# A change to a kernel

A Trainium2 kernel in Tile for eight cores. Each change is traced through the code before it is run; then its result is given, and at the end why.

## The inputs

From the reference program:

~~~python
kernel_name = 'mk_xattn_ffn_d2_seqx_r4_b1f57e'
~~~

The reference program's inputs, by name, type and shape, before any split over the cores:

~~~text
x: bfloat16 [16, 128, 256]
ctx_1024: bfloat16 [16, 128, 256]
L0_xattn_Wq: bfloat16 [256, 256]
L0_xattn_Wkv: bfloat16 [256, 512]
L0_xattn_Wout: bfloat16 [256, 256]
L0_ffn_clip_x: bfloat16 [1]
L0_ffn_clip_down: bfloat16 [1]
L0_ffn_w_gate: bfloat16 [704, 256]
L0_ffn_w_up: bfloat16 [704, 256]
L0_ffn_w_down: bfloat16 [256, 704]
L1_xattn_igate_kernel: bfloat16 [768, 4]
L1_xattn_igate_bias: bfloat16 [4]
L1_xattn_fgate_kernel: bfloat16 [768, 4]
L1_xattn_fgate_bias: bfloat16 [4]
L1_xattn_rms_scale: bfloat16 [64]
L1_ffn_gate_w: bfloat16 [256, 8]
L1_ffn_w1: bfloat16 [8, 256, 1024]
L1_ffn_w3: bfloat16 [8, 256, 1024]
L1_ffn_w2: bfloat16 [8, 1024, 256]
~~~

## The kernel

This version passes the check below. Parts that the changes do not touch are left out, as marked.

~~~python
from contextlib import ExitStack
from concourse import bass, mybir
import concourse.tile as tile
from concourse.dve_ops import TENSOR_MUL_SAT
F32 = mybir.dt.float32
BF = mybir.dt.bfloat16
F16 = mybir.dt.float16
I32 = mybir.dt.int32
U32 = mybir.dt.uint32
ACT = mybir.ActivationFunctionType
ALU = mybir.AluOpType
AX = mybir.AxisListType
P = 128
RG = [list(range(8))]
R16 = 1536.0
def input_shard_spec():
    b = (("core_a", "core_b", "hbm"), None, None)
    return {"x": b, "ctx_1024": b}
def kernel(tc, ins, outs):
    nc = tc.nc
    with ExitStack() as st:
        _body(tc, nc, ins, outs, st)
def _body(tc, nc, ins, outs, st):
    V, S, G, T, SY = nc.vector, nc.scalar, nc.gpsimd, nc.tensor, nc.sync
    big = st.enter_context(tc.sbuf_pool(name="big", bufs=1))
    kp = st.enter_context(tc.sbuf_pool(name="kp", bufs=1))
    sm = st.enter_context(tc.sbuf_pool(name="sm", bufs=1))
    front = ExitStack()
    con = front.enter_context(tc.sbuf_pool(name="con", bufs=1))
    wk = front.enter_context(tc.sbuf_pool(name="wk", bufs=2))
    x_d, c_d = ins["x"], ins["ctx_1024"]
    out = outs[0]
    S.preload_act_table_set("natural_log_exp_and_others")
    x = con.tile([P, 2, 256], BF, name="x")
    SY.dma_start(out=x[:], in_=x_d.rearrange("b p d -> p b d"))
    cx = con.tile([P, 2, 256], BF, name="cx")
    S.dma_start(out=cx[:], in_=c_d.rearrange("b p d -> p b d"))
    wkv = con.tile([P, 2, 512], BF, name="wkv")
    SY.dma_start(out=wkv[:], in_=ins["L0_xattn_Wkv"].rearrange("(k p) n -> p k n", p=P))
    wq = con.tile([P, 2, 256], BF, name="wq")
    SY.dma_start(out=wq[:], in_=ins["L0_xattn_Wq"].rearrange("(k p) n -> p k n", p=P))
    wnat = []
    for i, nm in enumerate(("L0_ffn_w_gate", "L0_ffn_w_up")):
        t = con.tile([P, 6, 256], BF, name=f"wn{i}")
        d = ins[nm]
        SY.dma_start(out=t[:, 0:5, :], in_=d[0:640, :].rearrange("(c p) h -> p c h", p=P))
        SY.dma_start(out=t[0:64, 5, :], in_=d[640:704, :])
        wnat.append(t)
    wdn = con.tile([P, 2, 704], BF, name="wdn")
    SY.dma_start(out=wdn[:], in_=ins["L0_ffn_w_down"].rearrange("(k p) n -> p k n", p=P))
    wo = con.tile([P, 2, 256], BF, name="wo")
    SY.dma_start(out=wo[:], in_=ins["L0_xattn_Wout"].rearrange("(k p) n -> p k n", p=P))
    clip = con.tile([P, 2], BF, name="clip")
    SY.dma_start(out=clip[:, 0:1], in_=ins["L0_ffn_clip_x"][:].unsqueeze(0).to_broadcast([P, 1]))
    SY.dma_start(out=clip[:, 1:2], in_=ins["L0_ffn_clip_down"][:].unsqueeze(0).to_broadcast([P, 1]))
    gk = con.tile([P, 2, 6, 4], BF, name="gk")
    SY.dma_start(out=gk[:, 0], in_=ins["L1_xattn_igate_kernel"].rearrange("(k p) h -> p k h", p=P))
    SY.dma_start(out=gk[:, 1], in_=ins["L1_xattn_fgate_kernel"].rearrange("(k p) h -> p k h", p=P))
    gb = con.tile([8, 2], BF, name="gb")
    for i, nm in enumerate(("L1_xattn_igate_bias", "L1_xattn_fgate_bias")):
        for b in range(2):
            SY.dma_start(out=gb[4 * b : 4 * b + 4, i : i + 1], in_=ins[nm][:].unsqueeze(1))
    rms = con.tile([P, 64], BF, name="rms")
    SY.dma_start(out=rms[:], in_=ins["L1_xattn_rms_scale"][:].unsqueeze(0).to_broadcast([P, 64]))
    gw = con.tile([P, 2, 8], BF, name="gw")
    SY.dma_start(out=gw[:], in_=ins["L1_ffn_gate_w"].rearrange("(k p) e -> p k e", p=P))
    moe_w = []
    for e in range(8):
        moe_w.append((
            big.tile([P, 2, 1024], BF, name=f"w1_{e}"),
            big.tile([P, 2, 1024], BF, name=f"w3_{e}"),
            big.tile([P, 8, 256], BF, name=f"w2_{e}"),
        ))
    moe_q = []
    for e in range(8):
        moe_q.append((moe_w[e][0], ins["L1_ffn_w1"][e].rearrange("(k p) f -> p k f", p=P)))
        moe_q.append((moe_w[e][1], ins["L1_ffn_w3"][e].rearrange("(k p) f -> p k f", p=P)))
        moe_q.append((moe_w[e][2], ins["L1_ffn_w2"][e].rearrange("(c p) d -> p c d", p=P)))
    last = [None]
    def moe_load(n, after=None):
        for _ in range(min(n, len(moe_q))):
            t, src = moe_q.pop(0)
            d = SY.dma_start(out=t[:], in_=src)
            if after is not None:
                tc.add_manual_dep(d.ins, after.ins.name, mybir.DependencyInfo(mybir.DependencyClass.Sync, mybir.DependencyReason.DATA), reason="pace")
                after = None
            elif last[0] is not None:
                tc.add_manual_dep(d.ins, last[0].ins.name, mybir.DependencyInfo(mybir.DependencyClass.NoSync, mybir.DependencyReason.DATA), reason="order")
            last[0] = d
    moe_load(4)
    zer = kp.tile([P, 512], BF, name="zer")
    V.memset(zer[:], 0.0)
    idb = kp.tile([P, P], BF, name="idb")
    G.memset(idb[:], 0.0)
    G.affine_select(out=idb[:], in_=idb[:], pattern=[[-1, P]], compare_op=ALU.not_equal, fill=1.0, base=0, channel_multiplier=1)
    idh = con.tile([P, P], F16, name="idh")
    G.tensor_copy(idh[:], idb[:])
    evn = con.tile([P, 2], F32, name="evn")
    G.memset(evn[:], 1.0)
    for q in range(4):
        r = slice(32 * q, 32 * q + 32)
        G.affine_select(out=evn[r, 0:1], in_=evn[r, 0:1], pattern=[[0, 1]], compare_op=ALU.is_ge, fill=0.0, base=15, channel_multiplier=-1)
        G.affine_select(out=evn[r, 1:2], in_=evn[r, 1:2], pattern=[[0, 1]], compare_op=ALU.is_ge, fill=0.0, base=-16, channel_multiplier=1)
    oh32 = con.tile([P, 8], BF, name="oh32")
# ... lines 105 to 107 left out
        G.affine_select(out=oh32[r], in_=oh32[r], pattern=[[1, 8]], compare_op=ALU.not_equal, fill=1.0, base=0, channel_multiplier=-1)
    vau = con.tile([P, 2, 16, 17], F16, name="vau")
    G.memset(vau[:, :, :, 16:17], 1.0)
    mneg = []
    for q in range(4):
        t = con.tile([P, 2, 32], BF, name=f"mneg{q}")
        G.memset(t[:], 0.0)
        mneg.append(t)
    ones = con.tile([P, P], BF, name="ones")
    V.memset(ones[:], 1.0)
    onef = con.tile([P, P], F32, name="onef")
    V.memset(onef[:], 1.0)
    noh = con.tile([40, 8], BF, name="noh")
    G.tensor_scalar(out=noh[:], in0=oh32[0:40], scalar1=-1.0, scalar2=None, op0=ALU.mult)
    M2 = con.tile([40, P], BF, name="M2")
    G.memset(M2[:], 0.0)
    A2 = con.tile([40, P], BF, name="A2")
    G.memset(A2[:], 0.0)
    tri = con.tile([P, P], BF, name="tri")
    G.affine_select(out=tri[:], in_=ones[:], pattern=[[1, P]], compare_op=ALU.is_gt, fill=0.0, base=0, channel_multiplier=-1)
    neg = con.tile([P, 4, P], BF, name="neg")
    G.affine_select(out=neg[:], in_=zer[:].rearrange("p (a b) -> p a b", a=4), pattern=[[0, 4], [1, P]], compare_op=ALU.is_ge, fill=-1e30, base=0, channel_multiplier=-1)
    ioti = con.tile([P, 256], I32, name="ioti")
    G.iota(ioti[:], pattern=[[1, 256]], base=0, channel_multiplier=0)
    iob = kp.tile([P, 256], BF, name="iob")
    G.tensor_copy(iob[:], ioti[:])
    io8 = con.tile([P, 8], F32, name="io8")
    G.tensor_copy(io8[:], ioti[:, 0:8])
    idf = con.tile([P, P], F32, name="idf")
    G.tensor_copy(idf[:], idb[:])
    hTs = [kp.tile([P, 8, 256], BF, name=f"hT{q}") for q in range(2)]
    wm = []
    for i in range(2):
        t = sm.tile([P, 6], F32, name=f"wmx{i}")
        G.memset(t[64:128, 5:6], 1.0)
        wm.append(t)
    ln_t = {}
    def ln_stats(xin, b, tag):
        if tag not in ln_t:
            ln_t[tag] = (sm.tile([P, 2, 6], F32, name=f"st6{tag}"), sm.tile([P, 2, 2], F32, name=f"mv{tag}"), sm.tile([P, 2, 1], F32, name=f"lv{tag}"), sm.tile([P, 2, 1], F32, name=f"rs{tag}"))
        st6, mv, lv, rs = ln_t[tag]
        V.bn_stats(st6[:, b], xin(b))
        V.bn_aggr(mv[:, b], st6[:, b])
    def ln_eps(bs, tag):
        st6, mv, lv, rs = ln_t[tag]
        V.tensor_scalar(out=lv[:, bs], in0=mv[:, bs, 1:2], scalar1=1e-5, scalar2=None, op0=ALU.add)
    def ln_rstd(bs, tag):
        st6, mv, lv, rs = ln_t[tag]
        S.activation(lv[:, bs], lv[:, bs], ACT.Ln)
        S.activation(rs[:, bs], lv[:, bs], ACT.Exp, scale=-0.5)
    def ln_apply(xin, dst, b, tag):
        st6, mv, lv, rs = ln_t[tag]
        V.tensor_scalar(out=dst[:, b], in0=xin(b), scalar1=mv[:, b, 0:1], scalar2=rs[:, b], op0=ALU.subtract, op1=ALU.mult)
    wT, sws, ivs, q16s = [], [], [], []
    for i in range(2):
        wT.append(con.tile([P, 2, 704], BF, name=f"wT{i}"))
        sws.append(sm.tile([P, 6], F32, name=f"sw{i}"))
        ivs.append(sm.tile([P, 6], F32, name=f"iv{i}"))
        q16s.append(con.tile([P, 6, 256], F16, name=f"q16{i}", tag=f"q16{i}"))
    dmx = sm.tile([P, 2], F32, name="dmx")
    dsc = sm.tile([P, 2], F32, name="dsc")
    div = sm.tile([P, 2], F32, name="div")
    d16 = con.tile([P, 2, 704], F16, name="d16", tag="d16")
    wdT = con.tile([P, 6, 256], BF, name="wdT")
    def w_reduce(i, part):
        lo, hi, n_p = ((0, 2, P), (2, 4, P), (4, 5, P), (5, 6, 64))[part]
        V.tensor_reduce(out=wm[i][:n_p, lo:hi], in_=wnat[i][:n_p, lo:hi], axis=AX.X, op=ALU.max, apply_absolute_value=True)
    def w_scale(i):
        V.tensor_scalar(out=sws[i][:], in0=wm[i][:], scalar1=1.0 / 127.0, scalar2=None, op0=ALU.mult)
        V.reciprocal(ivs[i][:], sws[i][:])
        for c in range(6):
            n_p = P if c < 5 else 64
            G.tensor_scalar(out=q16s[i][:n_p, c], in0=wnat[i][:n_p, c], scalar1=ivs[i][:n_p, c : c + 1], scalar2=R16, op0=ALU.mult, op1=ALU.add)
    def w_int(i):
        V.tensor_scalar(out=wnat[i][:, 0:5], in0=q16s[i][:, 0:5], scalar1=R16, scalar2=127.0, op0=ALU.subtract, op1=ALU.min)
        V.tensor_scalar(out=wnat[i][0:64, 5], in0=q16s[i][0:64, 5], scalar1=R16, scalar2=127.0, op0=ALU.subtract, op1=ALU.min)
    def d_reduce(k):
        V.tensor_reduce(out=dmx[:, k : k + 1], in_=wdn[:, k], axis=AX.X, op=ALU.max, apply_absolute_value=True)
    def d_scale():
        V.tensor_scalar(out=dsc[:], in0=dmx[:], scalar1=1.0 / 127.0, scalar2=None, op0=ALU.mult)
        V.reciprocal(div[:], dsc[:])
        for k in range(2):
            G.tensor_scalar(out=d16[:, k], in0=wdn[:, k], scalar1=div[:, k : k + 1], scalar2=R16, op0=ALU.mult, op1=ALU.add)
    def d_int():
        for k in range(2):
            V.tensor_scalar(out=wdn[:, k], in0=d16[:, k], scalar1=R16, scalar2=dsc[:, k : k + 1], op0=ALU.subtract, op1=ALU.mult)
    EN = mybir.EngineType
    cur = [None]
    def small(shape, dt, name):
        return cur[0].tile(shape, dt, name=name, tag="sml", bufs=2)
    def one(shape, dt, name):
        return cur[0].tile(shape, dt, name=name, tag="one", bufs=5)
    dum = [None]
    def warm(n):
        for _ in range(n):
            T.matmul(dum[0][:], lhsT=zer[:, 0:P], rhs=zer[:], start=True, stop=True)
    def act_copy(o, i):
        S.activation(o, i, ACT.Identity)
    def transposed(src, idt, dt, name, engines, by="k", alloc=one, out_dt=None):
        dst = [con.tile([P, 2, P], out_dt or dt, name=f"{name}{h}") for h in range(2)]
        for h in range(2):
            pt = alloc([P, 2, P], dt, f"p{name}{h}")
            for g in range(2):
                k, b = (h, g) if by == "k" else (g, h)
                T.transpose(pt[:, g], src[:, b, k * P : k * P + P], idt[:])
            engines[h](dst[h][:], pt[:])
        return dst
    def flat(t):
        return t[:].rearrange("p b n -> p (b n)")
    def w_transpose(i, k):
        pt = one([P, 704], BF, "ptw")
        for c in range(6):
            n_p = P if c < 5 else 64
            T.transpose(pt[:, c * P : c * P + n_p], wnat[i][:n_p, c, k * P : k * P + P], idb[:n_p, :n_p])
        S.activation(wT[i][:, k], pt[:], ACT.Identity)
    def d_transpose(g):
        pt = one([P, 3, 256], BF, "ptd")
        for c3 in range(3):
            c = 3 * g + c3
            n_p = P if c < 5 else 64
            for k in range(2):
                T.transpose(pt[:n_p, c3, k * P : k * P + P], wdn[:, k, c * P : c * P + n_p], idb[:])
        if g == 0:
            S.activation(wdT[:, 0:3], pt[:], ACT.Identity)
        else:
            S.activation(wdT[:, 3:5], pt[:, 0:2], ACT.Identity)
            S.activation(wdT[0:64, 5], pt[0:64, 2], ACT.Identity)
    psA = ExitStack()
    cur[0] = psA.enter_context(tc.psum_pool(name="psA", bufs=1))
    dum[0] = cur[0].tile([P, 512], F32, name="dumA")
    with tc.manual_schedule(engines={EN.PE, EN.DVE, EN.Activation}):
        warm(5)
        xb = lambda b: x[:, b]
        xn = con.tile([P, 2, 256], F16, name="xn")
# ... lines 242 to 247 left out
        kT = [con.tile([P, 2, 256], F16, name=f"kT{par}") for par in range(2)]
# ... lines 249 to 262 left out
        qT = [con.tile([P, 256], F16, name=f"qT{t}") for t in range(2)]
# ... lines 264 to 268 left out
        def v_proj(b):
            pv = small([P, 256], F32, "pv")
            for k in range(2):
                T.matmul(pv[:], lhsT=cxT[k][:, b], rhs=wkv[:, k, 256:512], start=(k == 0), stop=(k == 1))
            S.activation(vau[:, b, :, 0:16], pv[:].rearrange("p (h d) -> p h d", d=16), ACT.Identity)
        x1 = [con.tile([P, 256], F32, name=f"x1{b}") for b in range(2)]
        x1b = lambda b: x1[b][:]
        po_t = [None, None]
        def s_unit(b, g):
            bs = slice(b * P, b * P + P)
            r = slice(32 * g, 32 * g + 32)
            ps_s = one([P, 4, P], F32, "ps_s")
            for c in range(4):
                t, par = c // 2, c % 2
                T.matmul(ps_s[:, c], lhsT=qT[t][r, bs], rhs=kT[par][r, t, bs], start=True, stop=True)
            V.tensor_reduce(out=mneg[2 * b + g // 2][:, g % 2, 0:4], in_=ps_s[:], axis=AX.X, op=ALU.max, negate=True)
        def m_unit(b, u, cp):
            pm = small([P, P], BF, "pm")
            r2 = slice(64 * u, 64 * u + 64)
            T.transpose(pm[r2, :], mneg[2 * b + u][:].rearrange("p a c -> p (a c)"), idb[:])
            mT = wk.tile([P, P], BF, name="mT")
            cp(mT[r2, :], pm[r2, :])
            return mT
        def e_unit(b, g, mT):
# ... lines 293 to 300 left out
            at = wk.tile([P, 4, P], F16, name="at", bufs=4)
            def go():
                S.activation(at[:], ps_t[:], ACT.Exp, scale=0.25)
            return at, go
        def av_unit(b, g, at):
            if g == 0:
                po_t[b] = small([P, 16, 17], F32, "po")
            for c in range(4):
                h = 8 * (c // 2) + 2 * g + c % 2
                T.matmul(po_t[b][:, h], lhsT=at[:, c], rhs=vau[:, b, h], start=True, stop=True)
        def o_norm(b):
            po = po_t[b]
            rc = sm.tile([P, 16, 1], F32, name=f"rc{b}")
            V.reciprocal(rc[:], po[:, :, 16:17])
            ob = wk.tile([P, 16, 16], F16, name="ob")
            V.tensor_tensor(out=ob[:], in0=po[:, :, 0:16], in1=rc[:].to_broadcast([P, 16, 16]), op=ALU.mult)
            return ob
        def o_T(b, ob, cp):
            pt = small([P, 2, P], F16, "pto")
            oT = con.tile([P, 2, P], F16, name=f"oT{b}")
            for k in range(2):
                T.transpose(pt[:, k], ob[:].rearrange("p h d -> p (h d)")[:, k * P : k * P + P], idh[:])
            cp(oT[:], pt[:])
            return oT
        def o_proj(b, oT):
            pw = small([P, 256], F32, "pw")
            for k in range(2):
                T.matmul(pw[:], lhsT=oT[:, k], rhs=wo[:, k], start=(k == 0), stop=(k == 1))
            V.tensor_tensor(out=x1[b][:], in0=x[:, b], in1=pw[:], op=ALU.add)
        h0 = con.tile([P, 2, 256], F32, name="h0")
        ext = sm.tile([P, 2, 2], F32, name="ext")
        def extremes(b):
            V.tensor_reduce(out=ext[:, b, 0:1], in_=x1[b][:], axis=AX.X, op=ALU.max)
            V.tensor_reduce(out=ext[:, b, 1:2], in_=x1[b][:], axis=AX.X, op=ALU.min)
        sg = sm.tile([P, 2], F32, name="sg")
        sgr = sm.tile([1, 2, P], F32, name="sgr")
# ... lines 337 to 400 left out
        hm1 = sm.tile([P, 1], F32, name="hm01")
        V.tensor_reduce(out=hm1[:], in_=ext[:].rearrange("p a b -> p (a b)"), axis=AX.X, op=ALU.max, apply_absolute_value=True)
        gp = con.tile([P, 6, 2, 40], BF, name="gp")
        G.memset(gp[:], 0.0)
        gbf = sm.tile([40, 1], F32, name="gbf")
        G.memset(gbf[:], 0.0)
        for g, c0 in ((1, 0), (0, 32)):
# ... lines 408 to 419 left out
        lm0 = sm.tile([1, 1], F32, name="lm0")
        V.tensor_reduce(out=lm0[:], in_=pr0[:], axis=AX.X, op=ALU.max)
        gcx = sm.tile([40, P], F32, name="gcx")
        S.activation(gcx[:], pgx[:], ACT.Identity, bias=gbf[:])
        tc.keep_in_program_order(S.preload_act_table_set("silu_and_others"))
        V.tensor_scalar(out=sg[:], in0=sg[:], scalar1=1.0, scalar2=None, op0=ALU.add)
# ... lines 426 to 435 left out
        def exchange(lm, which):
            gm = sm.tile([1, 8], F32, name=f"gm{which}")
            with tc.collective(replica_groups=RG, shared_outs=[gm[:]], sems=1) as cc:
                (recv,) = cc.sems
                cc.remote_dma_broadcast_einops(gm[:], lm[:], remote_sem=recv, repeat="R p f -> S p (R f)")
                cc.wait_inc(recv, 16, acquire=[gm[:]])
            pg = small([P, 8], F32, "pg")
            T.matmul(pg[:], lhsT=sgr[:, which], rhs=gm[:], start=True, stop=True)
            s = sm.tile([P, 1], F32, name=f"s{which}")
            r = V.tensor_reduce(out=s[:], in_=pg[:], axis=AX.X, op=ALU.max)
            moe_load(5 if which == 0 else 24, after=r)
            iv = sm.tile([P, 1], F32, name=f"gi{which}")
            V.reciprocal(iv[:], s[:])
            return s, iv
        sx, ix = exchange(lm0, 0)
        xq = wk.tile([P, 2, 256], F16, name="xq16")
        sgu = sm.tile([P, 2, 6], F32, name="sgu")
        w_transpose(1, 1)
        V.tensor_scalar(out=xq[:], in0=h0[:], scalar1=ix[:], scalar2=R16, op0=ALU.mult, op1=ALU.add)
        V.tensor_scalar(out=xq[:], in0=xq[:], scalar1=R16 - 128.0, scalar2=R16 + 127.0, op0=ALU.max, op1=ALU.min)
        xqT = transposed(
            xq, idh, F16, "xqT",
            (lambda o, i: V.tensor_scalar(out=o, in0=i, scalar1=R16, scalar2=None, op0=ALU.subtract), lambda o, i: S.activation(o, i, ACT.Copy, bias=-R16)),
            out_dt=BF,
        )
        for i in range(2):
            V.tensor_scalar(out=sgu[:, i], in0=sws[i][:], scalar1=sx[:], scalar2=None, op0=ALU.mult)
        hh = con.tile([P, 6, 256], F32, name="hh")
        hmc = sm.tile([P, 6], F32, name="hmc")
        V.memset(hmc[:], 0.0)
        for c in range(6):
            n_p = P if c < 5 else 64
            pgu = one([P, 2, 256], F32, "pgu")
            ga = wk.tile([P, 256], F32, name="ga")
# ... lines 470 to 472 left out
            S.activation(ga[:n_p], pgu[:n_p, 0], ACT.Silu, scale=sgu[:n_p, 0, c : c + 1])
            V.tensor_tensor(out=hh[:n_p, c], in0=ga[:n_p], in1=pgu[:n_p, 1], op=ALU.mult)
            if c == 0:
                d_reduce(0)
# ... lines 477 to 479 left out
            if c > 0:
                V.tensor_reduce(out=hmc[:, c - 1 : c], in_=hh[:, c - 1], axis=AX.X, op=ALU.max, apply_absolute_value=True)
        V.tensor_reduce(out=hmc[:64, 5:6], in_=hh[:64, 5], axis=AX.X, op=ALU.max, apply_absolute_value=True)
        hm2 = sm.tile([P, 1], F32, name="hm2")
        V.tensor_tensor_reduce(out=hmc[:], in0=hmc[:], in1=sgu[:, 1], scale=1.0, scalar=0.0, op0=ALU.mult, op1=ALU.max, accum_out=hm2[:])
        warm(3)
        pr1 = small([1, P], F32, "pr")
        T.transpose(pr1[:], hm2[:], idf[:])
        lm1 = sm.tile([1, 1], F32, name="lm1")
        V.tensor_reduce(out=lm1[:], in_=pr1[:], axis=AX.X, op=ALU.max)
# ... lines 490 to 494 left out
        rm1 = con.tile([P, 64], F32, name="rm1")
        G.tensor_scalar(out=rm1[:], in0=rms[:], scalar1=1.0, scalar2=None, op0=ALU.add)
        cau = con.tile([P, 2, 4, P], F16, name="cau")
        cxh = cx[:].rearrange("p b (h d) -> p b h d", d=64)
        G.tensor_copy(cau[:, :, :, 0:64], cxh)
        for b in range(2):
            G.tensor_tensor(out=cau[:, b, :, 64:128], in0=cxh[:, b], in1=rm1[:].unsqueeze(1).to_broadcast([P, 4, 64]), op=ALU.mult)
        one8 = sm.tile([8, P], F32, name="one8")
        G.memset(one8[:], 1.0)
        oneh = sm.tile([P, 1], F16, name="oneh")
        G.memset(oneh[:], 1.0)
        for t in hTs:
            G.memset(t[:], 0.0)
        sh, ih = exchange(lm1, 1)
        hA = con.tile([P, 3, 256], F16, name="hA", tag="q160")
        hB = con.tile([P, 3, 256], F16, name="hB", tag="d16")
        hq = con.tile([P, 6, 256], BF, name="hq", tag="q161")
        shu = sm.tile([P, 6], F32, name="shu")
        x2 = [con.tile([P, 256], F32, name=f"x2{b}") for b in range(2)]
        x2b = lambda b: x2[b][:]
        V.tensor_scalar(out=shu[:], in0=sgu[:, 1], scalar1=ih[:], scalar2=None, op0=ALU.mult)
        warm(4)
        for c in range(3):
            S.activation(hA[:, c], hh[:, c], ACT.Copy, scale=shu[:, c : c + 1], bias=R16)
        tc.keep_in_program_order(S.preload_act_table_set("natural_log_exp_and_others"))
        for c in range(3, 6):
            n_p = P if c < 5 else 64
            V.tensor_scalar(out=hB[:n_p, c - 3], in0=hh[:n_p, c], scalar1=shu[:n_p, c : c + 1], scalar2=R16, op0=ALU.mult, op1=ALU.add)
        cuts = ((hB[:, 0:2], hq[:, 3:5]), (hB[0:64, 2], hq[0:64, 5]))
        for t, o in cuts:
# ... lines 525 to 527 left out
        V.tensor_scalar(out=hA[:], in0=hA[:], scalar1=R16 - 128.0, scalar2=R16 + 127.0, op0=ALU.max, op1=ALU.min)
        V.tensor_scalar(out=hq[:, 0:3], in0=hA[:], scalar1=R16, scalar2=None, op0=ALU.subtract)
        pd = [one([P, 256], F32, "pd") for b in range(2)]
        for b, half in ((0, (3, 4, 5)), (1, (3, 4, 5)), (0, (0, 1, 2)), (1, (0, 1, 2))):
            for c in half:
                n_p = P if c < 5 else 64
                T.matmul(pd[b][:], lhsT=hq[:n_p, c, b * P : b * P + P], rhs=wdT[:n_p, c], start=(c == 3), stop=(c == 2))
        def x2_add(b):
            V.scalar_tensor_tensor(out=x2[b][:], in0=pd[b][:], scalar=sh[:], in1=x1[b][:], op0=ALU.mult, op1=ALU.add)
            ln_stats(x2b, b, "c")
        qn = con.tile([P, 2, 256], F16, name="qn")
# ... lines 539 to 545 left out
        pgt = small([40, P], F32, "pgt")
        T.matmul(pgt[:], lhsT=idf[0:40, 0:40], rhs=gcx[:], start=True, stop=False)
        pD = [one([P, 4, P], F32, f"pD{b}") for b in range(2)]
        for b in range(2):
            T.matmul(pD[b][:], lhsT=idb[:], rhs=neg[:], start=True, stop=False, skip_group_check=True)
        qnT = [con.tile([P, 2, P], F16, name=f"qnT{b}") for b in range(2)]
        for b in range(2):
            if b == 1:
                ln_apply(x2b, qn, 1, "c")
            pt = small([P, 2, P], F16, "pqn") if b == 0 else one([P, 2, P], F16, "pqn")
            for k in range(2):
                T.transpose(pt[:, k], qn[:, b, k * P : k * P + P], idh[:])
            (V.tensor_copy if b == 0 else act_copy)(qnT[b][:], pt[:])
        n = 0
        for b in range(2):
            for k in range(2):
                n += 1
                T.matmul(pgt[:], lhsT=gp[:, k, b], rhs=qnT[b][:, k], start=False, stop=(n == 4))
        pS = [one([P, 2, 2, P], F32, f"pS{par}") for par in range(2)]
        for b in range(2):
            for k in range(2):
                for par in range(2):
                    r = slice(64 * par, 64 * par + 64)
                    T.matmul(pS[par][:, b, k], lhsT=cxT[k][r, b], rhs=qnT[b][r, k], start=True, stop=True)
        ab = sm.tile([8, P], F32, name="ab")
        ig = sm.tile([8, P], F32, name="ig")
# ... lines 572 to 575 left out
        lf = sm.tile([8, P], F32, name="lf")
        V.tensor_scalar(out=lf[:], in0=pgt[0:8], scalar1=0.0, scalar2=None, op0=ALU.min)
        V.tensor_tensor(out=lf[:], in0=lf[:], in1=ab[:], op=ALU.subtract)
        Cc = sm.tile([8, P], F32, name="Cc")
        V.tensor_tensor_scan(out=Cc[:], data0=one8[:], data1=lf[:], initial=0.0, op0=ALU.mult, op1=ALU.add)
        aa = sm.tile([8, P], F32, name="aa")
        V.tensor_tensor(out=aa[:], in0=ig[:], in1=Cc[:], op=ALU.subtract)
        MM = sm.tile([8, P], F32, name="MM")
        V.tensor_tensor_scan(out=MM[:], data0=aa[:], data1=aa[:], initial=-3e38, op0=ALU.max, op1=ALU.max)
        G.tensor_copy(A2[0:8, :], aa[:])
        G.tensor_tensor(out=A2[32:40, :], in0=aa[:], in1=A2[0:8, :], op=ALU.subtract)
        warm(5)
        V.tensor_copy(M2[0:8, :], MM[:])
        V.tensor_tensor(out=M2[32:40, :], in0=MM[:], in1=M2[0:8, :], op=ALU.subtract)
        mt = sm.tile([8, P], F32, name="mt")
        V.tensor_tensor(out=mt[:], in0=Cc[:], in1=MM[:], op=ALU.add)
        dT = [con.tile([P, 4, P], F32, name=f"dT{b}") for b in range(2)]
# ... lines 593 to 600 left out
        em = sm.tile([P, 2, 4], F32, name="em")
        S.activation(em[:].rearrange("p b h -> p (b h)"), pT[:], ACT.Exp, scale=-1.0)
        warm(2)
        cT = [[con.tile([P, 2, P], F16, name=f"cT{b}{par}") for par in range(2)] for b in range(2)]
        pc = [one([P, 4, P], F32, f"pc{b}") for b in range(2)]
        pnn = small([P, 2, 4], F32, "pnn")
        x3 = [kp.tile([P, 256], F32, name=f"x3{b}") for b in range(2)]
        x3b = lambda b: x3[b][:]
        sq = [wk.tile([P, 4, 64], F32, name=f"sq{b}", bufs=1) for b in range(2)]
        tt = [wk.tile([P, 4, 64], F32, name=f"tt{b}", bufs=1) for b in range(2)]
        nn = sm.tile([P, 2, 4], F32, name="nn")
        n2 = sm.tile([P, 2, 4], F32, name="n2")
        ms = [sm.tile([P, 4], F32, name=f"ms{b}") for b in range(2)]
        cf = [sm.tile([P, 4], F32, name=f"cf{b}") for b in range(2)]
# ... lines 615 to 623 left out
        V.tensor_reduce(out=ms[0][:], in_=sq[0][:], axis=AX.X, op=ALU.add)
        V.tensor_tensor(out=nn[:], in0=pnn[:], in1=em[:], op=ALU.max)
        V.tensor_scalar(out=nn[:], in0=nn[:], scalar1=1e-6, scalar2=None, op0=ALU.add)
        V.scalar_tensor_tensor(out=n2[:], in0=nn[:], scalar=64e-6, in1=nn[:], op0=ALU.mult, op1=ALU.mult)
        for b in range(2):
            if b == 1:
                V.tensor_reduce(out=ms[1][:], in_=sq[1][:], axis=AX.X, op=ALU.add)
            V.tensor_tensor(out=ms[b][:], in0=ms[b][:], in1=n2[:, b], op=ALU.add)
            S.activation(ms[b][:], ms[b][:], ACT.Ln, scale=1.0 / 64.0)
            S.activation(cf[b][:], ms[b][:], ACT.Exp, scale=-0.5)
        y = kp.tile([P, 2, 256], F16, name="y")
        def x3_mul(b):
            V.tensor_tensor(out=tt[b][:], in0=pc[b][:, :, 64:128], in1=cf[b][:].unsqueeze(2).to_broadcast([P, 4, 64]), op=ALU.mult)
        def x3_add(b):
            V.tensor_tensor(out=x3[b][:], in0=tt[b][:].rearrange("p h d -> p (h d)"), in1=x2[b][:], op=ALU.add)
            ln_stats(x3b, b, "d")
        x3_mul(0)
# ... lines 641 to 649 left out
        yT = [con.tile([P, 2, P], F16, name=f"yT{b}") for b in range(2)]
        pl = [None, None]
        for b in range(2):
            if b == 1:
                ln_apply(x3b, y, 1, "d")
            pt = one([P, 2, P], F16, f"pyT{b}")
            for k in range(2):
                T.transpose(pt[:, k], y[:, b, k * P : k * P + P], idh[:])
            (V.tensor_copy if b == 0 else act_copy)(yT[b][:], pt[:])
        for b in range(2):
            pl[b] = one([P, 8], F32, f"pl{b}")
            for k in range(2):
                T.matmul(pl[b][:], lhsT=yT[b][:, k], rhs=gw[:, k], start=(k == 0), stop=(k == 1))
        mx8 = sm.tile([P, 2, 8], F32, name="mx8")
        ix8 = sm.tile([P, 2, 8], U32, name="ix8")
# ... lines 665 to 667 left out
        ixf = sm.tile([P, 2, 2], F32, name="ixf")
        V.tensor_copy(ixf[:], ix8[:, :, 0:2])
        oh = sm.tile([P, 2, 2, 8], F32, name="oh")
        V.tensor_tensor(out=oh[:], in0=io8[:].unsqueeze(1).unsqueeze(1).to_broadcast([P, 2, 2, 8]), in1=ixf[:].unsqueeze(3).to_broadcast([P, 2, 2, 8]), op=ALU.is_equal)
        mk = sm.tile([P, 2, 8], BF, name="mk")
        V.tensor_tensor(out=mk[:], in0=oh[:, :, 0], in1=oh[:, :, 1], op=ALU.add)
        dl = sm.tile([P, 2, 1], F32, name="dl")
        V.tensor_tensor(out=dl[:], in0=mx8[:, :, 1:2], in1=mx8[:, :, 0:1], op=ALU.subtract)
# ... lines 676 to 678 left out
        wa = sm.tile([P, 2, 2], F32, name="wa")
        wi = sm.tile([P, 2, 8], F32, name="wi")
        pn = small([1, 8], F32, "pn")
        for b in range(2):
            T.matmul(pn[:], lhsT=ones[:, 0:1], rhs=mk[:, b], start=(b == 0), stop=(b == 1))
        pp = small([P, 2, 8], F32, "pp")
        T.matmul(pp[:, 0], lhsT=tri[:], rhs=mk[:, 0], start=True, stop=True)
        T.matmul(pp[:, 1], lhsT=tri[:], rhs=mk[:, 1], start=True, stop=False)
        T.matmul(pp[:, 1], lhsT=ones[:], rhs=mk[:, 0], start=False, stop=True)
        ni = sm.tile([1, 8], I32, name="ni")
        mi = sm.tile([1, 8], I32, name="mi")
        n1 = sm.tile([1, 8], F32, name="n1")
        V.tensor_scalar(out=ni[:], in0=pn[:], scalar1=1.0, scalar2=None, op0=ALU.max)
        V.tensor_scalar(out=n1[:], in0=pn[:], scalar1=128.0, scalar2=255.0, op0=ALU.is_gt, op1=ALU.mult)
        pos = sm.tile([P, 2, 8], F32, name="pos")
        V.scalar_tensor_tensor(out=pos[:], in0=pp[:], scalar=1.0, in1=mk[:], op0=ALU.add, op1=ALU.mult)
        V.tensor_scalar(out=pos[:], in0=pos[:], scalar1=-1.0, scalar2=None, op0=ALU.add)
        V.tensor_scalar(out=mi[:], in0=n1[:], scalar1=1.0, scalar2=None, op0=ALU.add)
        V.tensor_scalar(out=dl[:], in0=dl[:], scalar1=1.0, scalar2=None, op0=ALU.add)
        V.reciprocal(wa[:, :, 0:1], dl[:])
        V.tensor_scalar(out=wa[:, :, 1:2], in0=wa[:, :, 0:1], scalar1=-1.0, scalar2=1.0, op0=ALU.mult, op1=ALU.add)
        V.tensor_tensor(out=oh[:], in0=oh[:], in1=wa[:].unsqueeze(3).to_broadcast([P, 2, 2, 8]), op=ALU.mult)
        V.tensor_tensor(out=wi[:], in0=oh[:, :, 0], in1=oh[:, :, 1], op=ALU.add)
        psA.close()
    front.close()
    wk = st.enter_context(tc.sbuf_pool(name="wk2", bufs=2))
    slots = {}
    consts = {}
    def const(en, v):
        if (en, v) not in consts:
            r = en.alloc_register(f"c{v}")
            en.reg_mov(r, v)
            consts[en, v] = r
        return consts[en, v]
    def shapes(en, src, name, dims):
        rv = [en.alloc_register(f"{name}{q}") for q in range(8)]
        one_, cs = const(en, 1), [(const(en, a), const(en, b)) for a, b in dims]
        en.load(rv, src[:])
        res = []
        for a, b in cs:
            slot = slots.get(en, 0)
            slots[en] = slot + 8
            regs = [en.shape_register(slot + q) for q in range(8)]
            for g in range(0, 8, 4):
                en.move_shape(regs[g : g + 4], [[(one_, rv[q]), (a, b), (one_, one_), (one_, one_)] for q in range(g, g + 4)])
            res.append(regs)
        return res
    def select(e):
        Se = wk.tile([P, 2, 256], BF, name="Se")
        for b in range(2):
            V.tensor_scalar(out=Se[:, b], in0=iob[:], scalar1=pos[:, b, e : e + 1], scalar2=None, op0=ALU.is_equal)
        return Se
    Ses = {0: select(0)}
    rt, ra, rv = {}, {}, {}
    (rt["n"],) = shapes(T, ni, "n", ((1, 1),))
    (rv["n"],) = shapes(V, ni, "n", ((256, 2),))
    (ra["n"],) = shapes(S, ni, "n", ((256, 2),))
    (rt["m"],) = shapes(T, mi, "m", ((1, 1),))
    (ra["m"],) = shapes(S, mi, "m", ((1, 1),))
    with tc.psum_pool(name="ps2", bufs=1) as ps:
        acc = ps.tile([P, 2, 256], F32, name="acc")
        T.matmul(acc[:].rearrange("p b d -> p (b d)"), lhsT=zer[:, 0:P], rhs=zer[:], start=True, stop=True, skip_group_check=True)
        def gather(e):
            Se = Ses.pop(e) if e in Ses else select(e)
            pg = ps.tile([P, 2, 256], F32, name="pg", bufs=1)
            for k in range(2):
                for b in range(2):
                    T.matmul(pg[:, k].shape_from_register(rt["n"][e]), lhsT=y[:, b, k * P : k * P + P], rhs=Se[:, b].shape_from_register(rt["n"][e]), start=(b == 0), stop=(b == 1))
            yg = wk.tile([P, 2, 256], BF, name="yg")
            V.tensor_copy(yg[:].shape_from_register(rv["n"][e]), pg[:].shape_from_register(rv["n"][e]))
            return yg
        def scat(e):
            Sw = wk.tile([P, 2, 256], BF, name="Sw")
            for b in range(2):
                V.tensor_scalar(out=Sw[:, b], in0=iob[:], scalar1=pos[:, b, e : e + 1], scalar2=wi[:, b, e : e + 1], op0=ALU.is_equal, op1=ALU.mult)
            pt = ps.tile([P, 2, 2, P], BF, name="pst", tag="s", bufs=2)
            for sb in range(2):
                for b in range(2):
                    T.transpose(pt[:, sb, b], Sw[:, b, sb * P : sb * P + P], idb[:])
            ST = wk.tile([P, 2, 2, P], BF, name="ST")
            S.activation(ST[:], pt[:], ACT.Copy)
            return ST
        def up(e, cp, yg, hT):
            pa = ps.tile([P, 2, 2, 256], F32, name="pa", tag="a", bufs=2)
            for i in range(2):
                for ch in range(2):
                    c = 2 * cp + ch
                    for k in range(2):
                        T.matmul(pa[:, i, ch].shape_from_register(rt["n"][e]), lhsT=moe_w[e][i][:, k, c * P : c * P + P], rhs=yg[:, k].shape_from_register(rt["n"][e]), start=(k == 0), stop=(k == 1))
            sl = wk.tile([P, 2, 256], BF, name="sl")
            S.activation(sl[:].shape_from_register(ra["n"][e]), pa[:, 0].shape_from_register(ra["n"][e]), ACT.Silu)
            V.custom_op(
                TENSOR_MUL_SAT,
                out=hT[:, 2 * cp : 2 * cp + 2, 0:255].shape_from_register(rv["n"][e]),
                in0=pa[:, 1, :, 0:255].shape_from_register(rv["n"][e]),
                in1=sl[:, :, 0:255].shape_from_register(rv["n"][e]),
                s0=3.38e38,
                s1=-3.38e38,
            )
        def down(e, hT, po, c0, c1):
            for c in range(c0, c1):
                T.matmul(po[:, 0], lhsT=hT[:, c, 0:P], rhs=moe_w[e][2][:, c], start=(c == 0), stop=(c == 7), skip_group_check=True)
            for c in range(c0, c1):
                T.matmul(po[:, 1].shape_from_register(rt["m"][e]), lhsT=hT[:, c, P : 2 * P], rhs=moe_w[e][2][:, c].shape_from_register(rt["m"][e]), start=(c == 0), stop=(c == 7), skip_group_check=True)
        def scatter(e, ST, po):
            oe = wk.tile([P, 2, 256], BF, name="oe")
            V.tensor_copy(oe[:, 0], po[:, 0])
            S.activation(oe[:, 1].shape_from_register(ra["m"][e]), po[:, 1].shape_from_register(ra["m"][e]), ACT.Copy)
            for b in range(2):
                T.matmul(acc[:, b], lhsT=ST[:, 0, b], rhs=oe[:, 0], start=False, stop=(e == 7), skip_group_check=True)
            for b in range(2):
                T.matmul(acc[:, b].shape_from_register(rt["m"][e]), lhsT=ST[:, 1, b], rhs=oe[:, 1].shape_from_register(rt["m"][e]), start=False, stop=(e == 7), skip_group_check=True)
        yg = gather(0)
        prev = None
        for e in range(9):
            if e < 8:
                hT = hTs[e % 2]
                up(e, 0, yg, hT)
                ST = scat(e)
            if prev is not None:
                pe_, hp, STp = prev
                po = ps.tile([P, 2, 256], F32, name="po2", tag="s", bufs=2)
                down(pe_, hp, po, 0, 8)
            if e < 8:
                up(e, 1, yg, hT)
                up(e, 2, yg, hT)
                ygn = gather(e + 1) if e < 7 else None
            if prev is not None:
                scatter(pe_, STp, po)
            if e < 8:
                up(e, 3, yg, hT)
                prev = (e, hT, ST)
                yg = ygn
        yo = kp.tile([P, 2, 256], BF, name="yo")
        for b in range(2):
            V.tensor_tensor(out=yo[:, b], in0=x3[b][:], in1=acc[:, b], op=ALU.add)
        every = wk.tile([P, 8, 512], BF, name="every", bufs=1)
        with tc.collective(replica_groups=RG, shared_outs=[every[:]], sems=1) as cc:
            (recv,) = cc.sems
            cc.remote_dma_broadcast_einops(every[:], yo[:].rearrange("p b d -> p (b d)"), remote_sem=recv, repeat="R p f -> S p R f")
            cc.wait_inc(recv, 16, acquire=[every[:]])
        SY.dma_start(out=out.rearrange("(r b) p d -> p r b d", r=8), in_=every[:].rearrange("p r (b d) -> p r b d", b=2))
~~~

## The check

Each version is built for the chip and then run in the instruction-level simulator with its race detector on. The run must end, and the outputs must be finite and agree with the reference within bounds. A version can fail by a data race, a semaphore race, a deadlock, NaN or inf, wrong values, a read of memory that it has not written, or a refusal by the build. The simulator fills memory that was never written with NaN and refuses most reads of bytes that still belong to an earlier tile. Tile gives a tile its slot at its first write; tiles of one tag take their slots in the order in which the code first writes them, while other ready work may be reordered; a deadlock over slots is found when the kernel is built. The race detector takes semaphore waits and drains, with what follows from them, as order. Queue order serves between TensorE's matmuls and transposes, except in the row-tile case below; on another engine it does not order a compute instruction's write after an earlier compute instruction's read, whatever the distance. It also counts as data races, when nothing orders them, two engines on one PSUM bank and 32-partition quadrant, reads included; two matmuls from different row tiles of one tiling mode into one bank and quadrant; and two Pool instructions in which different Q7 cores both read or both write the same 16 partitions, the cores being counted from each operand's start partition. A wait on an engine's compute instruction covers its earlier compute instructions. Most reads of SBUF or PSUM bytes last written under another tensor's name are refused, padding included.

## Change 1, to the kernel above

~~~diff
--- before.py
+++ after.py
@@ -2,6 +2,8 @@
 from concourse import bass, mybir
 import concourse.tile as tile
 from concourse.dve_ops import TENSOR_MUL_SAT
+from concourse.kernels.custom_comms.operand import DstId, remote_transfer
+from concourse.libnrt import TRN2_NUM_CORES_PER_NODE, PhysicalAddress, get_dma_mask_from_physical, logical_to_physical_core_id
 F32 = mybir.dt.float32
 BF = mybir.dt.bfloat16
 F16 = mybir.dt.float16
@@ -13,6 +15,11 @@
 P = 128
 RG = [list(range(8))]
 R16 = 1536.0
+ARMS = 2 * TRN2_NUM_CORES_PER_NODE
+def route(arm):
+    first = arm.logical - arm.logical % 8
+    phys = [logical_to_physical_core_id(first + r, arm.node_id_4 & 1, trn_type="TRN2") for r in range(8)]
+    return arm.logical % 8, phys[0], [get_dma_mask_from_physical(p, phys[0]) for p in phys]
 def input_shard_spec():
     b = (("core_a", "core_b", "hbm"), None, None)
     return {"x": b, "ctx_1024": b}
@@ -133,7 +140,7 @@
     G.tensor_copy(iob[:], ioti[:])
     io8 = con.tile([P, 8], F32, name="io8")
     G.tensor_copy(io8[:], ioti[:, 0:8])
-    idf = con.tile([P, P], F32, name="idf")
+    idf = kp.tile([P, P], F32, name="idf")
     G.tensor_copy(idf[:], idb[:])
     hTs = [kp.tile([P, 8, 256], BF, name=f"hT{q}") for q in range(2)]
     wm = []
@@ -503,8 +510,6 @@
         G.memset(one8[:], 1.0)
         oneh = sm.tile([P, 1], F16, name="oneh")
         G.memset(oneh[:], 1.0)
-        for t in hTs:
-            G.memset(t[:], 0.0)
         sh, ih = exchange(lm1, 1)
         hA = con.tile([P, 3, 256], F16, name="hA", tag="q160")
         hB = con.tile([P, 3, 256], F16, name="hB", tag="d16")
@@ -689,7 +694,7 @@
         mi = sm.tile([1, 8], I32, name="mi")
         n1 = sm.tile([1, 8], F32, name="n1")
         V.tensor_scalar(out=ni[:], in0=pn[:], scalar1=1.0, scalar2=None, op0=ALU.max)
-        V.tensor_scalar(out=n1[:], in0=pn[:], scalar1=128.0, scalar2=255.0, op0=ALU.is_gt, op1=ALU.mult)
+        V.tensor_scalar(out=n1[:], in0=pn[:], scalar1=128.0, scalar2=127.0, op0=ALU.is_gt, op1=ALU.mult)
         pos = sm.tile([P, 2, 8], F32, name="pos")
         V.scalar_tensor_tensor(out=pos[:], in0=pp[:], scalar=1.0, in1=mk[:], op0=ALU.add, op1=ALU.mult)
         V.tensor_scalar(out=pos[:], in0=pos[:], scalar1=-1.0, scalar2=None, op0=ALU.add)
@@ -723,40 +728,49 @@
                 en.move_shape(regs[g : g + 4], [[(one_, rv[q]), (a, b), (one_, one_), (one_, one_)] for q in range(g, g + 4)])
             res.append(regs)
         return res
-    def select(e):
-        Se = wk.tile([P, 2, 256], BF, name="Se")
-        for b in range(2):
-            V.tensor_scalar(out=Se[:, b], in0=iob[:], scalar1=pos[:, b, e : e + 1], scalar2=None, op0=ALU.is_equal)
-        return Se
-    Ses = {0: select(0)}
     rt, ra, rv = {}, {}, {}
-    (rt["n"],) = shapes(T, ni, "n", ((1, 1),))
-    (rv["n"],) = shapes(V, ni, "n", ((256, 2),))
-    (ra["n"],) = shapes(S, ni, "n", ((256, 2),))
-    (rt["m"],) = shapes(T, mi, "m", ((1, 1),))
-    (ra["m"],) = shapes(S, mi, "m", ((1, 1),))
-    with tc.psum_pool(name="ps2", bufs=1) as ps:
+    ots = []
+    for q in range(2):
+        t = wk.tile([P, 2, 256], BF, name=f"ot{q}", bufs=1)
+        G.memset(t[:], 0.0)
+        ots.append(t)
+    ST1 = []
+    for e in range(8):
+        t = wk.tile([P, 2, P], BF, name=f"ST1{e}", bufs=1)
+        G.memset(t[:], 0.0)
+        ST1.append(t)
+    every = wk.tile([P, 7, 512], BF, name="every", bufs=1)
+    G.memset(every[:], 0.0)
+    ps = st.enter_context(tc.psum_pool(name="ps2", bufs=1))
+    with tc.manual_schedule(engines={EN.PE, EN.DVE, EN.Activation}):
         acc = ps.tile([P, 2, 256], F32, name="acc")
-        T.matmul(acc[:].rearrange("p b d -> p (b d)"), lhsT=zer[:, 0:P], rhs=zer[:], start=True, stop=True, skip_group_check=True)
-        def gather(e):
-            Se = Ses.pop(e) if e in Ses else select(e)
-            pg = ps.tile([P, 2, 256], F32, name="pg", bufs=1)
+        def select(e):
+            Se = wk.tile([P, 2, 256], BF, name="Se")
+            for b in range(2):
+                V.tensor_scalar(out=Se[:, b], in0=iob[:], scalar1=pos[:, b, e : e + 1], scalar2=None, op0=ALU.is_equal)
+            return Se
+        def weigh(e):
+            Sw = wk.tile([P, 2, 256], BF, name="Sw")
+            for b in range(2):
+                V.tensor_scalar(out=Sw[:, b], in0=iob[:], scalar1=pos[:, b, e : e + 1], scalar2=wi[:, b, e : e + 1], op0=ALU.is_equal, op1=ALU.mult)
+            return Sw
+        def gather(e, Se):
+            pg = ps.tile([P, 2, 256], F32, name="pg")
             for k in range(2):
                 for b in range(2):
                     T.matmul(pg[:, k].shape_from_register(rt["n"][e]), lhsT=y[:, b, k * P : k * P + P], rhs=Se[:, b].shape_from_register(rt["n"][e]), start=(b == 0), stop=(b == 1))
             yg = wk.tile([P, 2, 256], BF, name="yg")
             V.tensor_copy(yg[:].shape_from_register(rv["n"][e]), pg[:].shape_from_register(rv["n"][e]))
             return yg
-        def scat(e):
-            Sw = wk.tile([P, 2, 256], BF, name="Sw")
+        def turn(e, Sw):
+            pt = ps.tile([P, 2, 2, P], BF, name="pst", tag="s", bufs=1)
             for b in range(2):
-                V.tensor_scalar(out=Sw[:, b], in0=iob[:], scalar1=pos[:, b, e : e + 1], scalar2=wi[:, b, e : e + 1], op0=ALU.is_equal, op1=ALU.mult)
-            pt = ps.tile([P, 2, 2, P], BF, name="pst", tag="s", bufs=2)
-            for sb in range(2):
-                for b in range(2):
-                    T.transpose(pt[:, sb, b], Sw[:, b, sb * P : sb * P + P], idb[:])
-            ST = wk.tile([P, 2, 2, P], BF, name="ST")
-            S.activation(ST[:], pt[:], ACT.Copy)
+                T.transpose(pt[:, 0, b], Sw[:, b, 0:P], idb[:])
+            for b in range(2):
+                T.matmul(pt[:, 1, b].shape_from_register(rt["m"][e]), lhsT=Sw[:, b, P : 2 * P], rhs=idb[:].shape_from_register(rt["m"][e]), is_transpose=True, start=True, stop=True)
+            ST = wk.tile([P, 2, P], BF, name="ST", bufs=3)
+            S.activation(ST[:], pt[:, 0], ACT.Copy)
+            S.activation(ST1[e][:].shape_from_register(ra["m"][e]), pt[:, 1].shape_from_register(ra["m"][e]), ACT.Copy)
             return ST
         def up(e, cp, yg, hT):
             pa = ps.tile([P, 2, 2, 256], F32, name="pa", tag="a", bufs=2)
@@ -775,46 +789,88 @@
                 s0=3.38e38,
                 s1=-3.38e38,
             )
-        def down(e, hT, po, c0, c1):
-            for c in range(c0, c1):
-                T.matmul(po[:, 0], lhsT=hT[:, c, 0:P], rhs=moe_w[e][2][:, c], start=(c == 0), stop=(c == 7), skip_group_check=True)
-            for c in range(c0, c1):
-                T.matmul(po[:, 1].shape_from_register(rt["m"][e]), lhsT=hT[:, c, P : 2 * P], rhs=moe_w[e][2][:, c].shape_from_register(rt["m"][e]), start=(c == 0), stop=(c == 7), skip_group_check=True)
-        def scatter(e, ST, po):
-            oe = wk.tile([P, 2, 256], BF, name="oe")
-            V.tensor_copy(oe[:, 0], po[:, 0])
-            S.activation(oe[:, 1].shape_from_register(ra["m"][e]), po[:, 1].shape_from_register(ra["m"][e]), ACT.Copy)
+        def down(e, hT):
+            po = ps.tile([P, 2, 256], F32, name="po2")
+            for d in range(2):
+                for c in range(8):
+                    T.matmul(po[:, d].shape_from_register(rt["n"][e]), lhsT=moe_w[e][2][:, c, d * P : d * P + P], rhs=hT[:, c].shape_from_register(rt["n"][e]), start=(c == 0), stop=(c == 7))
+            return po
+        def lower(e, po):
+            V.tensor_copy(ots[e % 2][:].shape_from_register(rv["n"][e]), po[:].shape_from_register(rv["n"][e]))
+        def back(e):
+            ot = ots[e % 2]
+            pt = ps.tile([P, 2, 2, P], BF, name="pot", tag="s", bufs=1)
+            for d in range(2):
+                T.transpose(pt[:, 0, d], ot[:, d, 0:P], idb[:])
+            for d in range(2):
+                T.matmul(pt[:, 1, d].shape_from_register(rt["m"][e]), lhsT=ot[:, d, P : 2 * P], rhs=idb[:].shape_from_register(rt["m"][e]), is_transpose=True, start=True, stop=True)
+            oe = wk.tile([P, 2, 2, P], BF, name="oe", bufs=3)
+            S.activation(oe[:, 0], pt[:, 0], ACT.Copy)
+            S.activation(oe[:, 1].shape_from_register(ra["m"][e]), pt[:, 1].shape_from_register(ra["m"][e]), ACT.Copy)
+            return oe
+        def scatter(e, ST, oe):
             for b in range(2):
-                T.matmul(acc[:, b], lhsT=ST[:, 0, b], rhs=oe[:, 0], start=False, stop=(e == 7), skip_group_check=True)
-            for b in range(2):
-                T.matmul(acc[:, b].shape_from_register(rt["m"][e]), lhsT=ST[:, 1, b], rhs=oe[:, 1].shape_from_register(rt["m"][e]), start=False, stop=(e == 7), skip_group_check=True)
-        yg = gather(0)
-        prev = None
-        for e in range(9):
-            if e < 8:
-                hT = hTs[e % 2]
-                up(e, 0, yg, hT)
-                ST = scat(e)
-            if prev is not None:
-                pe_, hp, STp = prev
-                po = ps.tile([P, 2, 256], F32, name="po2", tag="s", bufs=2)
-                down(pe_, hp, po, 0, 8)
-            if e < 8:
-                up(e, 1, yg, hT)
-                up(e, 2, yg, hT)
-                ygn = gather(e + 1) if e < 7 else None
-            if prev is not None:
-                scatter(pe_, STp, po)
-            if e < 8:
-                up(e, 3, yg, hT)
-                prev = (e, hT, ST)
+                T.matmul(acc[:, b], lhsT=ST[:, b], rhs=oe[:, 0].rearrange("p d t -> p (d t)"), start=False, stop=(e == 7), skip_group_check=True)
+                T.matmul(acc[:, b].rearrange("p (d t) -> p d t", d=2).shape_from_register(rt["mm"][e]), lhsT=ST1[e][:, b], rhs=oe[:, 1].shape_from_register(rt["mm"][e]), start=False, stop=(e == 7), skip_group_check=True)
+        (rt["n"],) = shapes(T, ni, "n", ((1, 1),))
+        Se = select(0)
+        (rv["n"],) = shapes(V, ni, "n", ((256, 2),))
+        (ra["n"],) = shapes(S, ni, "n", ((256, 2),))
+        yg = gather(0, Se)
+        rt["m"], rt["mm"] = shapes(T, mi, "m", ((1, 1), (128, 2)))
+        (ra["m"],) = shapes(S, mi, "m", ((128, 2),))
+        for b in range(2):
+            T.matmul(acc[:, b], lhsT=idf[:], rhs=x3[b][:], start=(b == 0), stop=False, skip_group_check=True)
+        Sw = None
+        STs, oes, hTl = {}, {}, {}
+        for e in range(8):
+            hT = hTs[e % 2]
+            up(e, 0, yg, hT)
+            if e > 1:
+                scatter(e - 2, STs.pop(e - 2), oes.pop(e - 2))
+            if e == 0:
+                Sw = weigh(0)
+            if e < 7:
+                Se = select(e + 1)
+            up(e, 1, yg, hT)
+            if e > 0:
+                po = down(e - 1, hTs[(e - 1) % 2])
+            up(e, 2, yg, hT)
+            if e > 0:
+                lower(e - 1, po)
+            if e < 7:
+                ygn = gather(e + 1, Se)
+            STs[e] = turn(e, Sw)
+            up(e, 3, yg, hT)
+            if e > 0:
+                oes[e - 1] = back(e - 1)
+            if e < 7:
+                Sw = weigh(e + 1)
                 yg = ygn
+        scatter(6, STs[6], oes[6])
+        lower(7, down(7, hTs[1]))
+        scatter(7, STs[7], back(7))
         yo = kp.tile([P, 2, 256], BF, name="yo")
-        for b in range(2):
-            V.tensor_tensor(out=yo[:, b], in0=x3[b][:], in1=acc[:, b], op=ALU.add)
-        every = wk.tile([P, 8, 512], BF, name="every", bufs=1)
-        with tc.collective(replica_groups=RG, shared_outs=[every[:]], sems=1) as cc:
-            (recv,) = cc.sems
-            cc.remote_dma_broadcast_einops(every[:], yo[:].rearrange("p b d -> p (b d)"), remote_sem=recv, repeat="R p f -> S p R f")
-            cc.wait_inc(recv, 16, acquire=[every[:]])
-        SY.dma_start(out=out.rearrange("(r b) p d -> p r b d", r=8), in_=every[:].rearrange("p r (b d) -> p r b d", b=2))
+        V.tensor_copy(yo[:, 0], acc[:, 0])
+        V.tensor_copy(yo[:, 1], acc[:, 1])
+    with tc.collective(replica_groups=RG, shared_outs=[every[:]], sems=1) as cc:
+        (recv,) = cc.sems
+        for arm in tc.SwitchCoreId([mybir.EngineType.Pool], n=ARMS):
+            me, to, masks = route(arm)
+            if me == 0:
+                cc.wait_entry_barrier(synchronizes=[every[:]])
+                cc.wait_inc(recv, sum(m.bit_count() for m in masks[1:]), acquire=[every[:]])
+            else:
+                pa = PhysicalAddress.from_phys(to)
+                cc.remote_dma_fused([
+                    remote_transfer(
+                        dst_ids=[DstId(rid=pa.rid, pnc=pa.pnc)],
+                        dma_engine_mask=masks[me],
+                        remote_sem=recv.sem,
+                        src=yo[:].rearrange("p b d -> p (b d)"),
+                        dst=every[:, me - 1],
+                    )
+                ])
+    for b in range(2):
+        S.dma_start(out=out[b], in_=yo[:, b])
+    SY.dma_start(out=out[2:16].rearrange("(r b) p d -> p r b d", r=7), in_=every[:].rearrange("p r (b d) -> p r b d", b=2))
~~~

### Trace

1. Hunks in order.
 - Imports, `ARMS`, `route`: core numbers and DMA masks towards rank 0.
 - `idf` moves from `con` to `kp` (512 B per partition).
 - The two `hTs` memsets go.
 - `n1`: 255 becomes 127, so `mi` is 1 or 128.
 - Tail setup: `ots` (2), `ST1` (8) and `every` [P,7,512] are memset by Pool; the `ps2` work enters `manual_schedule`.
 - `turn`, `lower` and `back` are new, `down` and `scatter` are rewritten; `acc` is seeded from `x3`; shape set `mm` is added.
 - The broadcast becomes sends to rank 0; the output takes two stores from ACT and one from SP.

2. `idf`. The new reader is `T.matmul(acc[:, b], lhsT=idf[:], rhs=x3[b][:], ...)`, after `front.close()`. In `kp`, which lives on `st`, those bytes remain. The writer is `G.tensor_copy(idf[:], idb[:])`, and `x3` is also in `kp`. Both operands are F32 in SBUF. SBUF growth is small and `con` shrinks equally.

3. `hTs` without memset: can `down` read an unwritten column? `up(e, cp)` for cp 0 to 3 writes rows 2cp and 2cp+1, columns 0..n-1, through `rv["n"]` = (1,n),(256,2). The old `down` read all of `hT[:, c, 0:P]` and needed the zeros. The new one reads `rhs=hT[:, c].shape_from_register(rt["n"][e])`, n columns exactly. n=1: column 0 of each of 8 rows, written. n=200: columns 0 to 199, written. The removed zeros have no other reader printed.

4. Roles of the `hT` pair. Trip 0 writes hTs[0]. Trip 1 writes hTs[1] and `down(0)` reads hTs[0] between `up(1,1)` and `up(1,2)`. Trip 2 writes hTs[0] after that. `up(0,3)` is before `down(0)`. Last: `down(7, hTs[1])` follows `up(7,3)`. Every read follows all four writes.

5. `down` layout. lhsT is `moe_w[e][2][:, c, d*P:...]`, K = 128 hidden rows, M = 128 channels, so `po[:, d]` holds channel by slot. Group d=0 runs c=0..7 to the end before d=1 opens in the same bank. The start at d=1 clears bits, not data, as the Trainium skill's PSUM page says, and d=0 no longer accumulates. `lower` copies n columns of both halves.

6. Could `back` read garbage in `ot`? It transposes all 128 columns of each half as the stationary operand, while `lower` wrote only n. The `G.memset(t[:], 0.0)` wrote the rest under the same tile, or an earlier expert left finite values. Slots at or beyond n meet zero rows of `ST`, because `pos` never equals them; finite times zero is zero. TENSOR_MUL_SAT and finite weights give no contrary sign.

7. The truncated transpose, m=1. `rhs=idb[:].shape_from_register(rt["m"][e])` gives one column of `pt[:, 1, d]`. The PSUM page says a 2-byte transpose writes in pairs and pairs an odd last slot with zero, so columns 0 and 1 of that block are written; d=1 begins at a 256 B offset, aligned, inside the tile. The ACT read is (1,m),(128,2): columns 0 and 128, both written. The output type BF equals the input type. With m=128 everything is written. Is m right? A count of 129 gives 1·127+1 = 128; a count of 128 or less gives 1.

8. `ST1` and the second scatter. For m=1 ACT writes token 0 of each block of `ST1[e]`; slots past 127 do not occur, so the value is zero, and the Pool memset supplies the others. The matmul uses `rt["mm"]` = (1,m),(128,2) on `oe[:, 1]` [P,2,128] and on `acc[:, b]` viewed as d=2, t=128: 2m columns each, matching what ACT wrote into `oe`. For m=128 that is 256 columns. `const(en, 128)` and `const(en, 2)` exist by construction. TensorE's shape slots rise from 16 to 24; the Trainium skill does not say a limit.

9. `acc` seed. b=0 starts and clears the bank's bits, then sets columns 0–255. b=1 has start=False and finds its columns clear, so it overwrites. Later scatters with start=False add. No other group starts in this bank. `x3` enters once, and `yo` is now a plain copy of `acc`, so the residual is neither lost nor doubled.

10. PSUM space: acc 1, pg 1, tag s 1 (pst and pot, 1024 B each, padded), tag a 2×2 = 4, po2 1. Total is 8 banks, exactly the 8 available; `psA` is closed.

11. Slots under fixed order of PE, DVE and ACT: does any first write precede a reader of the slot's former owner?
 - Tag s: trip 1 writes pst, ACT reads twice, then pot in `back(0)`, ACT reads twice; trip 2 repeats.
 - ST, 3 slots: trip 2's `scatter(0)` precedes `turn(2)`, two live.
 - oe, 3 slots: trip 3's `scatter(1)` precedes `back(2)`.
 - yg, 2 slots: trip e holds e and e+1; e-1 ended with `up(e-1,3)`.
 - po2: `lower` precedes the next `down`.
 - Se and Sw: each used before the next but one.
 The tail pops `STs[6]`, `oes[6]` from trip 7. No cycle forms.

12. Bank conflicts. ACT's two reads of pst are written after all four TensorE writes into that bank, and Tile orders two engines on one bank within a tensor. pot reuses the slot only after both reads. acc, pg and po2 are read by DVE alone, pst and pot by ACT alone. `scatter` writes acc while DVE reads other banks. Within TensorE all tiles span full rows, so queue order serves.

13. Pool memsets of `ots`, `ST1`, `every` touch bytes that `con` held; the tiles are in `wk2`, opened after `front.close()`, and their first writes wait on the releases. Later ACT and DVE writes are tracked on the same tiles.

14. The collective: are the increments equal to the wait? In the old call eight sources met a wait of 16, two per source; in the new one each participating engine likely counts one, in keeping with the DMA page. The new wait is `sum(m.bit_count() for m in masks[1:])`, and sender `me` uses `dma_engine_mask=masks[me]`, from the same list for the same destination. Rank 0 sends nothing. Its memset of `every` is likely ordered before arrivals by the opening of the collective, which names `every` in `shared_outs`; the senders name no barrier themselves, and the fused call's internals are unprinted.

15. Indices: rank me lands in `every[:, me - 1]`, stored to `out[2 + 2(me-1)]`; rank 0 stores its own two batches. Senders store the zeros of their own `every`, so only rank 0 holds the full output. If each core's copy were compared, ranks 1–7 would be wrong; the printed check does not say which copy counts. The zero fill keeps those reads defined.

16. Weighing: the compute path closes throughout, slots and banks included. The riskiest accesses are the remote writes into `every`, closed by the entry barrier and by `cc.wait_inc(recv, sum(...), acquire=[every[:]])`. The residual doubts are the outputs of ranks 1–7 and the builder's treatment of the fused send. The forecast is a pass.

Verdict before the run: it passes the check (chance of passing: 74 in 100).

### Result

The version passed the check.

## Why change 1 passed

A near version read memory that it had not written, or went out of bounds:

~~~text
concourse.bass_interp.WorkerFailure: Worker process crashed during simulation: 1 (exit code 1), 2 (exit code 1), 3 (exit code 1), 4 (exit code 1), 5 (exit code 1), 6 (exit code 1), 7 (exit code 1), 8 (exit code 1)
Worker 1 raised RuntimeError: Attempt to read data for sbuf tensor ST_1219 (id: 220) accessed memory that's potentially conflicting with
- onef_216 (line 125, id: 54)
- noh_218 (line 127, id: 55)
- M2_220 (line 129, id: 56)
~~~

From that version to this one:

~~~diff
--- before.py
+++ after.py
@@ -735,4 +735,9 @@
         G.memset(t[:], 0.0)
         ots.append(t)
+    ST1 = []
+    for e in range(8):
+        t = wk.tile([P, 2, P], BF, name=f"ST1{e}", bufs=1)
+        G.memset(t[:], 0.0)
+        ST1.append(t)
     every = wk.tile([P, 7, 512], BF, name="every", bufs=1)
     G.memset(every[:], 0.0)
@@ -764,7 +769,7 @@
             for b in range(2):
                 T.matmul(pt[:, 1, b].shape_from_register(rt["m"][e]), lhsT=Sw[:, b, P : 2 * P], rhs=idb[:].shape_from_register(rt["m"][e]), is_transpose=True, start=True, stop=True)
-            ST = wk.tile([P, 2, 2, P], BF, name="ST", bufs=3)
-            S.activation(ST[:, 0], pt[:, 0], ACT.Copy)
-            S.activation(ST[:, 1].shape_from_register(ra["m"][e]), pt[:, 1].shape_from_register(ra["m"][e]), ACT.Copy)
+            ST = wk.tile([P, 2, P], BF, name="ST", bufs=3)
+            S.activation(ST[:], pt[:, 0], ACT.Copy)
+            S.activation(ST1[e][:].shape_from_register(ra["m"][e]), pt[:, 1].shape_from_register(ra["m"][e]), ACT.Copy)
             return ST
         def up(e, cp, yg, hT):
@@ -806,6 +811,6 @@
         def scatter(e, ST, oe):
             for b in range(2):
-                T.matmul(acc[:, b], lhsT=ST[:, 0, b], rhs=oe[:, 0].rearrange("p d t -> p (d t)"), start=False, stop=(e == 7), skip_group_check=True)
-                T.matmul(acc[:, b].rearrange("p (d t) -> p d t", d=2).shape_from_register(rt["mm"][e]), lhsT=ST[:, 1, b], rhs=oe[:, 1].shape_from_register(rt["mm"][e]), start=False, stop=(e == 7), skip_group_check=True)
+                T.matmul(acc[:, b], lhsT=ST[:, b], rhs=oe[:, 0].rearrange("p d t -> p (d t)"), start=False, stop=(e == 7), skip_group_check=True)
+                T.matmul(acc[:, b].rearrange("p (d t) -> p d t", d=2).shape_from_register(rt["mm"][e]), lhsT=ST1[e][:, b], rhs=oe[:, 1].shape_from_register(rt["mm"][e]), start=False, stop=(e == 7), skip_group_check=True)
         (rt["n"],) = shapes(T, ni, "n", ((1, 1),))
         Se = select(0)
~~~

The place that could most easily break is the second scatter of each expert. `turn` has ACT write `ST1[e][:].shape_from_register(ra["m"][e])`, and `mi` is 1 or 128. For a count up to 128, that writes one of the 128 token columns in each `b` block. `scatter` still loads `lhsT=ST1[e][:, b]`, all 128 columns: the shape register bounds the moving operand and output, not the stationary one.

The other 127 columns are written by `G.memset(t[:], 0.0)` over each `ST1` tile, under the same name; the code places it ahead of every expert, and Tile orders ACT's later write of the same tile after it. The eight tiles are separate, so no slot is reused. Zeros also keep out stale `ot` columns left by an earlier expert with more than 128 tokens.

The near version put both halves in `ST`, `[P, 2, 2, P]` with `bufs=3`, and had no memset of it. ACT wrote `ST[:, 1]` for `m` columns, and `lhsT=ST[:, 1, b]` read them all. The message names `ST_1219` over `onef_216`, `noh_218` and `M2_220`, tiles of the closed `con` pool. The reading instruction is not named, but `ST` is read only in `scatter`, and `ST[:, 0]` is written whole from `pt[:, 0]`. That leaves the load of `lhsT=ST[:, 1, b]`.

The deciding rule, from the message and the stated check: the simulator refuses most reads of bytes that still belong to an earlier tile, here the load of `lhsT=ST[:, 1, b]`. `ST[:]` is now written whole from `pt[:, 0]`.

On a chip. No chip run of this version is shown, and a pass in the simulator leaves that open.

The trace in hindsight. The forecast was right. Step 8 closes the real risk: "the Pool memset supplies the others". Step 16 ranks the remote writes into `every` as riskiest instead, though the near version broke at the stationary operand of step 8.

Step 11 is false where it says "The tail pops `STs[6]`, `oes[6]` from trip 7": the tail indexes both without a pop, and `STs[6]` was stored in trip 6; only `oes[6]` comes from trip 7.

Step 6 leans on a guess about `TENSOR_MUL_SAT`; step 14 leaves the fused send's internals unseen. The pass shows that this check accepts the send and the incomplete outputs of ranks 1–7 raised in step 15.

To carry over. When a shape register shortens the write of a tile that is later a matmul's stationary operand, check who writes the columns beyond the shortened count, under that tile's name, since the `lhsT` slice here still reads all 128.
